# A change to a kernel

A Trainium2 kernel in raw Bass. Each change is traced through the code before it is run; then its result is given, and at the end why.

## The inputs

From the reference program:

~~~python
kernel_name = 'mk_xattn_ffn_d4_seqx_r8_367e93'
~~~

The reference program's inputs, by name, type and shape:

~~~text
x: float32 [4, 512, 128]
ctx_1024: float32 [4, 77, 128]
mask_BxS2_bf1: bool [4, 77]
mask_Bx1xSxS2_fk1: float32 [4, 1, 512, 77]
mask_BxS2_bk0: bool [4, 77]
L0_xattn_Wq: float32 [128, 128]
L0_xattn_bq: float32 [128]
L0_xattn_Wk: float32 [128, 128]
L0_xattn_bk: float32 [128]
L0_xattn_Wv: float32 [128, 128]
L0_xattn_bv: float32 [128]
L0_xattn_Wo: float32 [128, 128]
L0_xattn_bo: float32 [128]
L0_ffn_Wg: float32 [128, 8]
L0_ffn_gamma: float32 [8, 128]
L0_ffn_beta: float32 [8, 128]
L0_ffn_W1: float32 [8, 128, 512]
L0_ffn_b1: float32 [8, 512]
L0_ffn_W2: float32 [8, 512, 128]
L0_ffn_b2: float32 [8, 128]
L1_xattn_ln_x_g: float32 [128]
L1_xattn_ln_x_b: float32 [128]
L1_xattn_ln_l_g: float32 [128]
L1_xattn_ln_l_b: float32 [128]
L1_xattn_qn_g: float32 [64]
L1_xattn_kn_g: float32 [64]
L1_xattn_Wq: float32 [128, 1024]
L1_xattn_Wkv: float32 [128, 2048]
L1_xattn_Wout: float32 [1024, 128]
L1_xattn_bout: float32 [128]
L1_ffn_router_w: float32 [8, 128]
L1_ffn_actor_w1: float32 [50, 128]
L1_ffn_actor_b1: float32 [50]
L1_ffn_actor_w2: float32 [6, 50]
L1_ffn_actor_b2: float32 [6]
L1_ffn_gate_w: float32 [8, 336, 128]
L1_ffn_up_w: float32 [8, 336, 128]
L1_ffn_down_w: float32 [8, 128, 336]
L2_xattn_wq: float32 [128, 128]
L2_xattn_bq: float32 [128]
L2_xattn_wk: float32 [128, 128]
L2_xattn_bk: float32 [128]
L2_xattn_wv: float32 [128, 128]
L2_xattn_bv: float32 [128]
L2_xattn_wo: float32 [128, 128]
L2_xattn_bo: float32 [128]
L2_ffn_P_w: float32 [64, 128]
L2_ffn_U1: float32 [12, 64]
L2_ffn_U2: float32 [12, 64]
L2_ffn_U3: float32 [12, 64]
L2_ffn_W1: float32 [12, 512, 128]
L2_ffn_W2: float32 [12, 128, 512]
L2_ffn_b2: float32 [12, 128]
L3_xattn_ln_gamma: float32 [128]
L3_xattn_ln_beta: float32 [128]
L3_xattn_Wq: float32 [128, 512]
L3_xattn_Wkv: float32 [128, 1024]
L3_xattn_Wout: float32 [512, 128]
L3_ffn_router_w: float32 [128, 8]
L3_ffn_router_b: float32 [8]
L3_ffn_sw1: float32 [128, 256]
L3_ffn_sb1: float32 [256]
L3_ffn_sw2: float32 [256, 128]
L3_ffn_sb2: float32 [128]
L3_ffn_rw1: float32 [8, 128, 256]
L3_ffn_rb1: float32 [8, 256]
L3_ffn_rw2: float32 [8, 256, 128]
L3_ffn_rb2: float32 [8, 128]
~~~

## The kernel

This version passes the check below. Parts that the changes do not touch are left out, as marked.

~~~python
import math
from collections import namedtuple
from contextlib import ExitStack
import concourse.bass as bass
from concourse import mybir
F32 = mybir.dt.float32
F32R = mybir.dt.float32r
U8 = mybir.dt.uint8
U32 = mybir.dt.uint32
ALU = mybir.AluOpType
ACT = mybir.ActivationFunctionType
AX = mybir.AxisListType
P = 128
BATCH, SEQ, KEYS = 4, 512, 77
TILES = BATCH * SEQ // P
# ... lines 16 to 24 left out
class Core:
    def __init__(self, nc, ctx, dram, layers):
        self.nc, self.ctx, self.dram, self.layers = nc, ctx, dram, layers
        self.ps = ctx.enter_context(nc.psum_tensor("banks", [P, 8, 512], F32))
# ... lines 29 to 45 left out
    def sb(self, ctx, name, shape, dt=F32):
        return ctx.enter_context(self.nc.sbuf_tensor(f"sb_{name}", shape, dt))
# ... lines 48 to 80 left out
def constants(c, norm, fetch):
# ... lines 82 to 84 left out
    early = c.ctx.enter_context(ExitStack())
    made = LatentContext(c, early)
# ... lines 87 to 136 left out
    return made, early
# ... lines 138 to 157 left out
class Norm:
    def __init__(self, c, tag, turn, early=3, inner_eps=None, gain=None, shift=None, split=False):
        self.early = early
        self.c, self.split, self.inner_eps, self.gain, self.shift = c, split, inner_eps, gain, shift
# ... lines 162 to 209 left out
    def turn(self, pe, b, bank):
        pe.wait_ge(self.staged, b + 1)
        for t in range(TPB):
            ins = pe.transpose(self.c.ps[:, bank, t * P:(t + 1) * P], self.stage[:, b % HALVES, t, :], self.c.ident[:])
        ins.then_inc(self.turned, 1)
# ... lines 215 to 227 left out
    def wait(self, eng, b=BATCH - 1):
# ... lines 229 to 234 left out
def cross_attention(c, norm, fetch, nxt, tag, H, D, score_scale, mask):
    nc, ps = c.nc, c.ps
    FB = H * D // P
    HB = H // FB
    GROUP = 4
    COLS = P // GROUP if FB == 1 else D
    GROUPS = H // GROUP
    PROBS = TPB
    biased = split = FB == 1
    on_pe = split and mask == "scaled"
    def masked_on_pe(n):
        return on_pe and n < TILES and n % 2 == 1
    with ExitStack() as ctx:
# ... lines 248 to 250 left out
        kdiag = c.sb(ctx, f"{tag}_kdiag", [P, BATCH, FB, HB, KEYS], F32R if split else F32)
        if split:
# ... lines 253 to 281 left out
        PV, Y, Q = (6, 7, (6, 6)) if split else (5, 6, (7, 4))
        if split:
# ... lines 284 to 291 left out
        AHEAD, SCORES_AT = 3, GROUPS - 2 if split else GROUPS
        def later(n, k):
            return 0 <= n + k < TILES
        with nc.Block() as block:
# ... lines 296 to 301 left out
            def _(pool):
# ... lines 303 to 330 left out
                if split:
                    low_keys(0)
                if split:
# ... lines 334 to 336 left out
                if split:
# ... lines 338 to 340 left out
                for n in range(TILES):
                    if split and n % TPB == 2 and n // TPB + 1 < BATCH:
# ... lines 343 to 346 left out
                    if split and n in (3, 6):
                        low_keys(n // 3 + 1)
                    if biased and n == 4:
                        norm.wait(pool)
                        add_bias(HALVES)
            @block.tensor
            def _(pe):
                fetch.wait(pe, "w")
                for j in range(FB):
                    pe.matmul(ps[:, K_AT[j], 0:BATCH * KEYS], wk[:, j * P:(j + 1) * P], c.ctxT[:].rearrange("p b k -> p (b k)"),
                              start=True, stop=True).then_inc(k_done, 1)
                for b in range(BATCH):
                    if FB > 1:
                        pe.wait_ge(kT_ready, b + 1)
                    at = ps[0:KEYS, V_AT, b * P:(b + 1) * P] if FB == 1 else ps[0:KEYS, V_AT[b], :]
                    pe.matmul(at, c.ctxT[:, b, :], wv[:], start=True, stop=True).then_inc(v_done, 1)
                def queries(b, j):
                    if j >= 2:
                        pe.wait_ge(q_ready, b * FB + j - 1)
                    pe.matmul(ps[:, Q[j % 2], :], wq[:, j * P:(j + 1) * P], c.normT[:, b * SEQ:(b + 1) * SEQ], start=True, stop=True).then_inc(q_done, 1)
                def wait_scores_read(n):
                    if mask is None or masked_on_pe(n):
                        pe.wait_ge(shifted, n + 1)
                    else:
                        pe.wait_ge(masked, masks_added(n) + 1)
                def scores(n):
                    b, i = n // TPB, n % TPB
                    if i == 0 and split:
                        pe.wait_ge(kdiag_low_ready, b + 1)
                        pe.wait_ge(q_low_ready, b + 1)
                    elif i == 0:
                        pe.wait_ge(q_ready, b * FB + FB)
                    if i == 0:
                        pe.wait_ge(kdiag_ready, (b + 1) * FB)
                    if n > 0:
                        wait_scores_read(n - 1)
                    t = i * P
                    keys = kdiag[:, b:b + 1]
                    if split:
                        high, low = (x[:, b:b + 1].rearrange("p b j (g h) k -> p (b j g) (h k)", g=BANKS) for x in (kdiag, kdiag_low))
                        for g in range(BANKS):
                            last = split_product(pe, ps[:, g, 0:H // BANKS * KEYS], (q_high[:, b % HALVES, t:t + P], q_low[:, b % HALVES, t:t + P]),
                                                 (high[:, g], low[:, g]), stop=not masked_on_pe(n))
                        if masked_on_pe(n):
                            if n == 1:
                                pe.wait_ge(eye_ready, 1)
                            pe.wait_ge(mask_parted, n // 2 + 1)
                            for x in (mask_high, mask_low):
                                for g in range(BANKS):
                                    last = pe.matmul(ps[:, g, 0:H // BANKS * KEYS], eye[:], x[:, n // 2, :], start=False, stop=x is mask_low)
                    else:
                        for j in range(FB):
                            last = pe.matmul(ps[:, j // 2, j % 2 * HB * KEYS:(j % 2 + 1) * HB * KEYS], qT[:, b % HALVES, j, t:t + P],
                                             keys[:, :, j].rearrange("p b h k -> p (b h k)"), start=True, stop=True)
                    last.then_inc(scored, 1)
                def turn(n, g):
                    pe.wait_ge(normed, n * 2 + g * 2 // GROUPS + 1)
                    if g >= 2:
                        pe.wait_ge(turn_read, n * GROUPS + g - 1)
                    for a in range(GROUP):
                        h = g * GROUP + a
                        last = pe.transpose(ps[0:KEYS, TURN + g % 2, a * P:(a + 1) * P], prob[:, n % PROBS, h * KEYS:(h + 1) * KEYS], c.ident[:])
                    last.then_inc(turned, 1)
                def product(n, g):
                    if n == 0 and g == 0 and biased:
                        pe.wait_ge(v_ready, GROUP)
                    pe.wait_ge(turn_read, n * GROUPS + g + 1)
                    for a in range(GROUP):
                        h = g * GROUP + a
                        if FB == 1:
                            last = pe.matmul(ps[a * COLS:(a + 1) * COLS, PV, 0:P], v_all[:, n // TPB, h, :], probT[:, h, :], start=(g == 0), stop=(g == GROUPS - 1))
                        else:
                            last = pe.matmul(ps[h % 2 * D:(h % 2 + 1) * D, PV, h // 2 * P:(h // 2 + 1) * P], v_all[:, n // TPB, h, :], probT[:, h, :], start=True, stop=True)
                    if g == GROUPS - 1:
                        last.then_inc(pv_done, 1)
                def output(n):
                    pe.wait_ge(mixed_ready, n + 1)
                    pe.wait_ge(y_added, n + 1)
                    for j in range(FB):
                        last = pe.matmul(ps[:, Y, 0:P], mixedT[:, j * P:(j + 1) * P], wo[:, j, :], start=(j == 0), stop=(j == FB - 1))
                    last.then_inc(y_done, 1)
                def tile(n):
                    project = list(range(FB)) if n % TPB == 0 and later(n, TPB) else []
# ... lines 430 to 450 stand in the diff
                for j in range(FB):
                    queries(0, j)
                if split:
                    keep_busy(pe, c, TURN, 10)
                for n in range(AHEAD):
                    scores(n)
                    if n == 0 and split:
                        keep_busy(pe, c, TURN, 10)
                    if n == 1:
                        norm.turn(pe, 2, TURN)
                        norm.turn(pe, 3, TURN + 1)
                        if split:
                            keep_busy(pe, c, PV, 12)
                norm.wait(pe)
                for n in range(TILES):
# ... lines 466 to 471 stand in the diff
                if biased:
                    act.wait_ge(k_done, 1)
                    act.activation(kT[:, 0, :], ps[:, K_AT[0], 0:BATCH * KEYS], ACT.Identity, bias=c.vec(f"{tag}_bk")).then_inc(kT_ready, 1)
                    act.wait_ge(kT_ready, 1)
                    act.activation(kT_high[:], kT[:], ACT.Copy).then_inc(k_high_ready, 1)
                    if on_pe:
                        fetch.wait(act, "mask")
                        act.activation(mask_raw[:], masks, ACT.Copy, scale=-1e9).then_inc(mask_scaled, 1)
                else:
                    for j in range(FB):
                        act.wait_ge(k_done, j + 1)
                        act.activation(kT[:, j, :], ps[:, K_AT[j], 0:BATCH * KEYS], ACT.Copy).then_inc(kT_ready, 1)
                    for b in range(BATCH):
                        act.wait_ge(v_done, b + 1)
                        act.activation(v_all[:, b].rearrange("k h v -> k (h v)"), ps[0:KEYS, V_AT[b], :], ACT.Copy).then_inc(v_ready, 1)
                norm.roots(act, norm.early, BATCH)
                def queries(b, j):
                    act.wait_ge(q_done, b * FB + j + 1)
                    if biased:
                        act.activation(qT[:, b % HALVES, j, :], ps[:, Q[j % 2], :], ACT.Identity, bias=bq[:], scale=score_scale).then_inc(q_ready, 1)
                    else:
                        act.activation(qT[:, b % HALVES, j, :], ps[:, Q[j % 2], :], ACT.Copy, scale=score_scale).then_inc(q_ready, 1)
                def high_queries(b):
                    act.wait_ge(q_ready, b + 1)
                    act.activation(q_high[:, b % HALVES], qT[:, b % HALVES, 0, :], ACT.Copy).then_inc(q_high_ready, 1)
                def exps(n):
                    act.wait_ge(shifted, n + 1)
                    act.activation(prob[:, n % PROBS, :], prob[:, n % PROBS, :], ACT.Exp).then_inc(exped, 1)
                def group_turned(n, g):
                    act.wait_ge(turned, n * GROUPS + g + 1)
                    act.activation(probT[:, g * GROUP:(g + 1) * GROUP, :].rearrange("k h t -> k (h t)"), ps[0:KEYS, TURN + g % 2, :], ACT.Copy).then_inc(turn_read, 1)
                def mixed(n):
                    act.wait_ge(pv_done, n + 1)
                    act.activation(mixedT[:], ps[:, PV, 0:FB * P], ACT.Copy).then_inc(mixed_ready, 1)
                def tile(n):
                    project = list(range(FB)) if n % TPB == 0 and later(n, TPB) else []
                    for g in range(GROUPS):
                        if project:
                            queries(n // TPB + 1, project.pop(0))
                        if g == SCORES_AT and later(n, 2):
                            exps(n + 2)
                        group_turned(n, g)
                    for j in project:
                        queries(n // TPB + 1, j)
                    mixed(n)
                    if SCORES_AT == GROUPS and later(n, 2):
                        exps(n + 2)
                    if split and n % TPB == 0 and later(n, TPB):
                        high_queries(n // TPB + 1)
                if biased:
                    act.wait_ge(prepared, 1)
                for j in range(FB):
                    queries(0, j)
                if split:
                    high_queries(0)
                if on_pe:
                    act.wait_ge(mask_scaled, 1)
                    act.activation(mask_high[:].rearrange("p n (h k) -> p n h k", k=KEYS), bcast(mask_raw[:, 1:TILES:2], [None, TPB, None]),
                                   ACT.Copy).then_inc(mask_high_ready, 1)
                exps(0)
                norm.take(act, 2, TURN)
                norm.take(act, 3, TURN + 1)
                exps(1)
                for n in range(TILES):
                    tile(n)
                    if n == TILES - 2:
                        nxt.norm.roots(act, 0, 3)
                nxt.norm.take(act, 0, 0)
                nxt.norm.take(act, 1, 1)
            @block.vector
            def _(dve):
                if biased:
                    dve.tensor_scalar(bq[:], c.vec(f"{tag}_bq"), score_scale, None, ALU.mult).then_inc(prepared, 1)
                def spread_keys(b):
                    member = c.head16[:].rearrange("p (a g) -> p g a", g=GROUP) if FB == 1 else c.pairsum[:, 0:P:D].unsqueeze(1)
                    for j in range(FB):
                        dve.wait_ge(k_high_ready if split else kT_ready, j + 1)
                        dve.tensor_tensor(kdiag[:, b, j].rearrange("p (g a) k -> p g a k", g=member.shape[1]),
                                          bcast((kT_high if split else kT)[:, j, b * KEYS:(b + 1) * KEYS], list(member.shape[1:]) + [None]),
                                          bcast(member, [None, None, KEYS]), ALU.mult).then_inc(kdiag_ready, 1)
                norm.moments(dve, norm.early, BATCH)
                if split:
# ... lines 554 to 556 left out
                norm.scales(dve, norm.early, BATCH)
# ... lines 558 to 814 left out
def dense_experts(c, norm, fetch, nxt, tag, router_kind, kind, R, F, lag):
# ... lines 816 to 818 left out
    GROUP = 1 if gated else 2
# ... lines 820 to 824 left out
    with ExitStack() as ctx:
# ... lines 826 to 850 left out
        with nc.Block() as block:
# ... lines 852 to 1010 left out
            def _(act):
# ... lines 1012 to 1040 left out
                norm.roots(act, norm.early, BATCH)
# ... lines 1042 to 1059 left out
            def _(dve):
# ... lines 1061 to 1124 left out
                norm.moments(dve, norm.early, BATCH)
                if folded:
                    shifted(0)
                norm.scales(dve, norm.early, BATCH)
# ... lines 1129 to 1231 left out
def latent_attention(c, norm, fetch, nxt, made):
# ... lines 1233 to 1240 left out
    for turn in range(TURNS + 1):
# ... lines 1242 to 1248 left out
    with ExitStack() as ctx:
# ... lines 1250 to 1294 left out
        with nc.Block() as block:
# ... lines 1296 to 1352 left out
            def _(pe):
                def project(out, p, kind, tokens):
# ... lines 1355 to 1363 left out
                def use_side(kind, of):
# ... lines 1365 to 1369 left out
                    if kind == KL:
# ... lines 1371 to 1374 left out
                        last = project(out, p, 1, norm.parts(b * SEQ, (b + 1) * SEQ))
                    elif kind == Q:
                        last = project(out, p, 0, norm.parts(b * SEQ, (b + 1) * SEQ))
# ... lines 1378 to 1400 left out
                    elif kind == KC:
                        pe.wait_ge(w_parted, of + 1)
                        last = project(out[:, 0:BATCH * KEYS], of, 1, (made.cT_high[:], made.cT_low[:]))
# ... lines 1404 to 1455 left out
                def product(turn, k):
                    p, b = turn // BATCH, turn % BATCH
                    pe.wait_ge(exped, turn * CHUNKS + k + 1)
                    if k == 0 and turn > 0:
                        pe.wait_ge(mixed_ready, turn)
                    for h in range(2):
                        if k < TPB:
                            last = pe.matmul(O[HEAD[h]], v[:, turn % 2, k, HEAD[h]], probT[:, k, h, :], start=(k == 0), stop=False)
                        else:
                            last = pe.matmul(O[HEAD[h]], vc[:, p % 2, b, HEAD[h]], probT[0:KEYS, k, h, :], start=False, stop=True)
                    last.then_inc(pv_done, 1)
# ... lines 1467 to 1507 left out
                for turn in range(TURNS):
# ... lines 1509 to 1515 left out
                    if turn > 0:
                        product(turn - 1, 2)
# ... lines 1518 to 1522 left out
                    if turn > 0:
                        product(turn - 1, 3)
# ... lines 1525 to 1529 left out
                    if turn > 0:
                        use_side(SUM, turn - 1)
                        product(turn - 1, 4)
# ... lines 1533 to 1539 left out
                    product(turn, 0)
# ... lines 1541 to 1545 left out
                    product(turn, 1)
# ... lines 1547 to 1550 left out
                for k in (2, 3, 4):
                    product(TURNS - 1, k)
# ... lines 1553 to 1557 left out
            def _(act):
                norm.roots(act, norm.early, BATCH)
# ... lines 1560 to 1661 left out
            def _(dve):
# ... lines 1663 to 1712 left out
                norm.moments(dve, norm.early, BATCH)
# ... lines 1714 to 1718 left out
                norm.scales(dve, norm.early, BATCH)
# ... lines 1720 to 1782 left out
def mixture_addressed(c, norm, fetch, nxt):
    nc, ps, tag = c.nc, c.ps, "L2f"
    L, HID, ADDR, K = 12, 512, 64, 3
    FB = HID // P
# ... lines 1787 to 1789 left out
    with ExitStack() as ctx:
# ... lines 1791 to 1819 left out
        with nc.Block() as block:
# ... lines 1821 to 1886 left out
                def turn(n):
                    pe.wait_ge(gelu_ready, n + 1)
                    if n >= 2:
                        pe.wait_ge(turn_read, n - 1)
                    for f in range(FB):
                        last = pe.transpose(ps[:, TURN + n % 2, f * P:(f + 1) * P], hid[:, n, f * P:(f + 1) * P], c.ident[:])
                    last.then_inc(turned, 1)
# ... lines 1894 to 1938 left out
            def _(act):
                norm.roots(act, norm.early, BATCH)
# ... lines 1941 to 1967 left out
            def _(dve):
                step = InOrder(dve, order)
                norm.moments(dve, norm.early, BATCH)
                norm.part(dve, 0)
                norm.scales(dve, norm.early, BATCH)
# ... lines 1973 to 2070 left out
def program(nc, dram, out, layers=(0, 8)):
    with ExitStack() as ctx:
# ... lines 2073 to 2094 left out
        norms = [
            Norm(c, "L0", 0),
            Norm(c, "L0f", 1, inner_eps=1e-6, split=True),
            Norm(c, "L1", 2, early=2, inner_eps=1e-5, gain=c.vec("L1_lg"), shift=c.vec("L1_lb"), split=True),
            Norm(c, "L1f", 3, early=2, split=True),
            Norm(c, "L2", 4, early=2),
            Norm(c, "L2f", 5, split=True),
            Norm(c, "L3", 6, inner_eps=1e-5, gain=c.vec("L3_g"), shift=c.vec("L3_b")),
            Norm(c, "L3f", 7, split=True),
        ]
        made, early = constants(c, norms[layers[0]], fetches[layers[0]])
# ... lines 2106 to 2115 left out
        for i in range(layers[0], layers[1]):
            if i > 2:
                early.close()
# ... lines 2119 to 2145 left out
    both = lambda n: np.concatenate([a[f"L3_ffn_s{n}"][None], a[f"L3_ffn_r{n}"]])
# ... lines 2147 to 2184 left out
~~~

## The check

Each version is built for the chip and then run in the instruction-level simulator with its race detector on. The run must end, and the outputs must be finite and agree with the reference within bounds. A version can fail by a data race, a semaphore race, a deadlock, NaN or inf, wrong values, a read of memory that it has not written, or a refusal by the build. The simulator fills memory that was never written with NaN and refuses most reads of bytes that still belong to an earlier tile. The race detector takes semaphore waits and drains, with what follows from them, as order. Queue order serves between TensorE's matmuls and transposes, except in the row-tile case below; on another engine it does not order a compute instruction's write after an earlier compute instruction's read, whatever the distance. It also counts as data races, when nothing orders them, two engines on one PSUM bank and 32-partition quadrant, reads included; two matmuls from different row tiles of one tiling mode into one bank and quadrant; and two Pool instructions in which different Q7 cores both read or both write the same 16 partitions, the cores being counted from each operand's start partition. A wait on an engine's compute instruction covers its earlier compute instructions. Most reads of SBUF or PSUM bytes last written under another tensor's name are refused, padding included.

## Change 1, to the kernel above

~~~diff
--- before.py
+++ after.py
@@ -430,21 +430,27 @@
                     def next_queries():
                         if project:
                             queries(n // TPB + 1, project.pop(0))
+                    early = split and project and n > 0
+                    if early:
+                        output(n - 1)
                     next_queries()
                     turn(n, 0)
                     next_queries()
                     turn(n, 1)
                     next_queries()
-                    for g in range(GROUPS):
-                        if g > 0 and g + 1 < GROUPS:
+                    if n > 0 and not early:
+                        output(n - 1)
+                    for g in range(0, GROUPS, 2):
+                        if g > 0:
+                            turn(n, g)
                             turn(n, g + 1)
                         if g == SCORES_AT and later(n, AHEAD):
                             scores(n + AHEAD)
-                        product(n, g)
-                        next_queries()
+                        for x in range(g, g + 2):
+                            product(n, x)
+                            next_queries()
                     if SCORES_AT == GROUPS and later(n, AHEAD):
                         scores(n + AHEAD)
-                    output(n)
                 if not biased:
                     pe.wait_ge(v_ready, BATCH)
                 norm.wait(pe, 0)
@@ -466,6 +472,7 @@
                     tile(n)
                 wait_scores_read(TILES - 1)
                 nxt.norm.turn(pe, 0, 0)
+                output(TILES - 1)
                 nxt.norm.turn(pe, 1, 1)
             @block.scalar
             def _(act):
~~~

### Trace

1. The diff, hunk by hunk.
- Hunk 1, head of `tile(n)`: adds `early`; when true, `output(n - 1)` runs before the first `next_queries()`. Touches bank Y, `mixedT`, `wo`, `mixed_ready`, `y_added`, `y_done`, and the Q bank.
- Hunk 1, middle: when `early` is false and n > 0, `output(n - 1)` follows `turn(n, 0)` and `turn(n, 1)`.
- Hunk 1, loop: g steps by 2. Turns g and g+1 go together, then scores, then two products. Touches banks TURN, TURN+1 and PV, plus `turn_read`, `probT` and `prob`.
- Hunk 1, end: `output(n)` leaves tile n.
- Hunk 2: `output(TILES - 1)` goes between `nxt.norm.turn(pe, 0, 0)` and `nxt.norm.turn(pe, 1, 1)`.

2. Is every output issued exactly once? TILES = 4*512/128 = 16. In the split form FB = 1, and `project` is non-empty for n = 0, 4, 8. `later(12, 4)` tests 16 < 16 and fails. At n = 0, `early` is False and n > 0 is false, so there is no output. At n = 1, `early` is an empty list, so output(0) follows the turns. At n = 4, `early` is True, taken before `pop`, so output(3) comes first and the second branch is skipped. At n = 12, output(11) follows the turns. At n = 15, output(14) does, and the tail gives output(15). For FB > 1, `early` is False throughout, with outputs 0..14 in tiles 1..15. The count is 16 in increasing order, so the `mixed_ready` and `y_done` counts keep their meaning.

3. Are all groups covered by the stepped loop? The split form indexes with `c.head16`, which suggests 16 heads and GROUPS = 4. Then SCORES_AT = 2, which range(0, 4, 2) visits. Turns: 0 and 1 before the loop, 2 and 3 at g = 2. Products: 0, 1, 2, 3. The two-bank-pair form with 8 heads has GROUPS = 2. Only g = 0 is visited, products 0 and 1 run, and scores follow the loop because SCORES_AT == GROUPS. An odd GROUPS would break this, but the drawn H sits at call sites left out. `SCORES_AT = GROUPS - 2` is even whenever GROUPS is.

4. Can a turn overwrite a TURN bank that ACT still reads? turn(n, 2) waits `turn_read` >= 4n+1, which is group 0 read. turn(n, 3) waits 4n+2, group 1 read. turn(n+1, 0) has no such wait, but product(n, 3) waited for 4n+4 earlier on the same queue. The removed output(n) was not carrying that order. Closed by `pe.wait_ge(turn_read, n * GROUPS + g + 1)`.

5. Can the regrouped turns deadlock with ACT? ACT runs group_turned 0, 1, then `exps(n + 2)`, then groups 2 and 3. At g = 2, PE issues both turns needing only reads 4n+1 and 4n+2. Then scores(n+3) waits for the scores of n+2 to be read. ACT's exps(n+2) needs `shifted` n+3, which concerns scores issued in tile n-1. Neither needs product 2, and product 2 needs only group 2 read. No cycle appears between these two engines.

6. PV bank: product(n, 0) writes with start=True where ACT's `mixed(n-1)` read. Formerly output(n-1), with `pe.wait_ge(mixed_ready, n + 1)`, stood at the end of tile n-1. Now for n = 1, output(0) waits `mixed_ready` >= 1 before the loop, hence before product(1, 0). At n = 4, output(3) waits for 4 earlier still. Every product of tile n > 0 remains behind mixed(n-1).

7. Q bank in the split form is 6, the same as PV. At n = 4 the query matmul would write bank 6 while ACT might be reading PV of tile 3. That is a collision in the sense of the Trainium skill's PSUM page, which counts a TensorE write against a ScalarE read of one bank and quadrant. output(3) runs before `next_queries()` exactly here and waits `mixed_ready` >= 4. n = 8 is alike, and n = 0 has no earlier mixed. Then product(4, 0) overwrites the query result. It waits `turn_read` >= 17, and ACT issues `queries(2, 0)` before `group_turned(4, 0)`, so that wait covers the query read. In the FB > 1 form Q = (7, 4), PV = 5 and Y = 6, so early queries meet neither PV nor Y.

8. FB > 1 queries: with four projections, three go before output and one after product 0. j = 2 waits for query 0 read and j = 3 for query 1 read. ACT reads query 0, group 0, query 1, group 1. Before reaching them it needs only mixed(n-1) and exps(n+1), neither waiting on output(n-1) directly. The order is live as far as ACT shows.

9. `mixedT` is a single buffer: may mixed(n) overwrite it before output(n-1) reads it? mixed(n) waits `pv_done` >= n+1, which rides product(n, GROUPS-1), behind output(n-1) on PE. MATMULs complete in program order by the TensorE page. For `probT`, group_turned(n+1, 0) waits on a transpose behind all products of n. For `prob`, reuse four tiles later follows scores(n+4), issued in tile n+1 after all turns of n. All three orders hold.

10. Y bank: output(n) still waits `y_added` >= n+1 before start=True. The reader on the DVE side is left out, but its pairing with `y_done` keeps its counts. The later output makes no `y_done` cover less PE work.

11. Could DVE wait for y_done of tile n-1 before its share of the work behind normed for tile n? turn(n, 0) waits `normed` >= 2n+1 and, outside the early tiles, now stands before output(n-1). Such a DVE order would deadlock at n = 1. The DVE loop is left out. What is printed: exps run two tiles ahead. ACT in split needs shifted(n+2) before mixed(n), and PE needs the scores of n+2 read before the old output(n). So DVE already does softmax work for later tiles before it adds y(n). exps(n+1) is complete in tile n-1, so normalising n+1 before adding y(n) is possible and natural, though unproven. This stays open.

12. Tail: turn(nxt, 0) waits `staged` >= 1 and now precedes output(15). Batch 0 needs only tiles 0..3. ACT runs `nxt.norm.roots(act, 0, 3)` before tile(15), so DVE's moments for batches 0..2 must precede the final y. Whether scales and staging also precede it is left out. Bank 0 is free after `wait_scores_read(TILES - 1)`, and Y is neither 0 nor 1. ACT's take follows mixed(15), so output(15) is not held by it.

13. Weighing. The riskiest new access is the query matmul into bank 6 at n = 4 and 8, closed by the early output with its `mixed_ready` wait. The remaining exposure is a deadlock through the unseen DVE order, at tile 1 or at the tail. The printed pipeline, with work two to three tiles ahead and roots before tile 15, leans against it. The forecast is a pass.

Verdict before the run: it passes the check (chance of passing: 77 in 100).

### Result

The version passed the check. It also gave the right result on a Trainium2 chip.

## Why change 1 passed

A near version failed with a data race:

~~~text
PsumBankConflict: PSUM bank conflict (core 0): Activation READ(banks) and the earlier PE WRITE(banks) both use PSUM bank 6, partitions 0-31, and nothing orders them: the earlier instruction is PE instruction #275 and engine Activation is only synchronized with PE instructions through #274.
Prior Instruction I-632 :  PE Matmult out=[dt.float32@banks_set+3072:[[4096, 128], [1, 512]]] in=[dt.float32@sb_normT_set+1024:[[2048, 128], [1, 512]], dt.float32@sb_fetched0_set+256:[[2300, 128], [1, 128]]] start_tensor_calc=True stop_tensor_calc=True tile_size=(128, 128) tile_position=(0, 0)  update:S[L0_q_done]++1
[cut]
~~~

From that version to this one:

~~~diff
--- before.py
+++ after.py
@@ -431,4 +431,7 @@
                         if project:
                             queries(n // TPB + 1, project.pop(0))
+                    early = split and project and n > 0
+                    if early:
+                        output(n - 1)
                     next_queries()
                     turn(n, 0)
@@ -436,5 +439,5 @@
                     turn(n, 1)
                     next_queries()
-                    if n > 0:
+                    if n > 0 and not early:
                         output(n - 1)
                     for g in range(0, GROUPS, 2):
~~~

The tightest place is bank 6 in the split form: `PV, Y, Q = (6, 7, (6, 6))` gives the attention product and the query projection the same bank. With outputs deferred by a tile, tile 4 opens with `queries(2, 0)`, while ACT may still be in `mixed(3)`, reading `ps[:, PV, 0:FB * P]`. The added `if early:` / `output(n - 1)` comes first. Its `pe.wait_ge(mixed_ready, n + 1)` requires `mixed_ready` >= 4, which is met only when that read is done. Tile 8 works the same way, with `output(7)`. `and not early` keeps the output from running twice.

The near version lacked `early`, so the query matmul preceded `output(n - 1)`. Its message shows a PE write at banks+3072, which is 6 * 512, from `sb_normT` at offset 1024, which is batch 2: the `queries(2, 0)` matmul of tile 4. The conflicting Activation read is likely `mixed(3)`, ordered only through PE #274, likely the last product of tile 3.

The message states the rule: one bank and quadrant, two engines, nothing ordering them. The Trainium skill's PSUM page calls this a hardware error. The order was also needed for the data, since the query would overwrite unread products. The near version has no chip run shown.

The trace in hindsight. The forecast was right. Step 7 decided it: it named the query write into bank 6 at tiles 4 and 8, and closed it with the early output and `mixed_ready` >= 4, the point the near version's message confirms. Recounted: output waits, `turn_read` >= 17, and sixteen outputs in order all hold. Step 3's 16 and 8 heads and step 8's four projections rest on call sites left out. Steps 10, 11 and 12 rest on the omitted DVE code. The result settles their doubts: the DVE order does not deadlock against outputs issued after the next turns, nor at the tail, and the stepped loop covers every group.

To carry over. When a PE step that waits for an evacuation is moved later, list each matmul it now follows and check whether any writes the bank being evacuated, particularly in the trips that add a projection sharing that bank.
